# A change to a kernel

A Trainium2 kernel in raw Bass. Each change is traced through the code before it is run; then its result is given, and at the end why.

## The inputs

From the reference program:

~~~python
kernel_name = 'mk_decoder_preln_d1_seqx_r4_6ab490'
~~~

The reference program's inputs, by name, type and shape:

~~~text
x: float32 [8, 256, 512]
ctx_2048: float32 [8, 256, 512]
L0_attn_w_qkv: float32 [1536, 512]
L0_attn_w_out: float32 [512, 512]
L0_xattn_encoding: float32 [2, 1, 1, 512, 16]
L0_xattn_Wq: float32 [256, 256]
L0_xattn_bq: float32 [256]
L0_xattn_Wk: float32 [256, 256]
L0_xattn_bk: float32 [256]
L0_xattn_Wv: float32 [256, 256]
L0_xattn_bv: float32 [256]
L0_xattn_Wm: float32 [256, 256]
L0_xattn_bm: float32 [256]
L0_ffn_Wg: float32 [16, 512]
L0_ffn_W1: float32 [16, 352, 512]
L0_ffn_W3: float32 [16, 352, 512]
L0_ffn_W2: float32 [16, 512, 352]
L0_ffn_Ws1: float32 [704, 512]
L0_ffn_Ws3: float32 [704, 512]
L0_ffn_Ws2: float32 [512, 704]
~~~

## The kernel

This version passes the check below. Parts that the changes do not touch are left out, as marked.

~~~python
import numpy as np
import concourse.bass as bass
from concourse import mybir
from contextlib import ExitStack
P = 128
B, S, D = 8, 256, 512
T = B * S
NT = T // P
H = 16
G = 512
DC = D // P
HD = D // H
CH = S
CC = CH // P
XHD = CH // H
E, GR, EG = 16, 4, 4
TOPK, TOPK_G = 4, 2
SH = 2
EA = E + SH
I = 352
IC = (I + P - 1) // P
IP = IC * P
I_ROWS = [min(P, I - c * P) for c in range(IC)]
EW = 2 * DC * I
WC = EW + IC * D
# ... lines 26 to 28 left out
TILES = 2 * ((MAX_TILES + 1) // 2) + 4
OWNER = 16
CLEARS = 3
CT = -(-TILES // (CLEARS * T // G))
SPARE = TILES - T * TOPK // P
# ... lines 34 to 46 left out
class Chain:
    def __init__(self, engine, sem, per_round=0, turn=0):
        self.engine, self.sem, self.n = engine, sem, 0
# ... lines 50 to 54 left out
    def then_wait(self, instruction):
        self.engine.wait_ge(self.sem, self(instruction))
# ... lines 57 to 63 left out
def layer_norm(nc, name, x_sb, xn, ident, rows=None, source=None, before=lambda block: None, after=lambda block: None):
    with ExitStack() as ctx:
        sb = lambda n, s, d: ctx.enter_context(nc.sbuf_tensor(f"{name}_{n}", s, d))
        sem = lambda n: ctx.enter_context(nc.semaphore(f"{name}_{n}"))
# ... lines 68 to 72 left out
        pair = sb("pair", [P, 4, 2, D], F16)
# ... lines 74 to 78 left out
        block = ctx.enter_context(nc.Block())
        @block.sync
        def _(sp):
            if source is not None:
                for q in range(4):
                    sp.dma_start(x_sb[:, 4 * q:4 * q + 4, :],
                                 source[4 * q:4 * q + 4].rearrange("t p d -> p t d")).then_inc(loaded[q], 16)
        before(block)
        @block.vector
        def _(dve):
# ... lines 89 to 97 left out
            nc.vector.tensor_scalar(std[:, :], moments[:, :, 1], EPS, None, ALU.add).then_inc(moments_ready, 1)
            dve.wait_ge(std_ready, 1)
            link.then_wait(nc.vector.reciprocal(rstd[:, :], std[:, :]))
            def normalise(t):
                if t >= 4:
                    dve.wait_ge(low_ready, t - 3)
                nc.vector.tensor_scalar(norm[:, t % 4, :], x_sb[:, t, :], moments[:, t, 0:1], rstd[:, t:t + 1],
                                        ALU.subtract, ALU.mult).then_inc(norm_ready, 1)
            def keep_rows(t):
                dve.wait_ge(low_ready, t + 1)
                nc.vector.tensor_copy(rows[:, t, :, :], pair[:, t % 4, :, :]).then_inc(row_kept, 1)
            normalise(0)
            normalise(1)
            for t in range(NT):
# ... lines 112 to 114 left out
                nc.vector.tensor_tensor(pair[:, t % 4, 1, :], norm[:, t % 4, :], pair[:, t % 4, 0, :],
                                        ALU.subtract).then_inc(low_ready, 1)
# ... lines 117 to 121 left out
        def _(act):
            act.wait_ge(moments_ready, 1)
            nc.scalar.activation(std[:, :], std[:, :], ACT.Sqrt).then_inc(std_ready, 1)
            def keep(t):
                act.wait_ge(turn_ready, t + 1)
                nc.scalar.activation(
                    xn[:, :, :, t * P:(t + 1) * P].rearrange("p h c n -> p (h c) n"),
                    turned[:, t % 4, :, :, :].rearrange("p h c n -> p (h c) n"), ACT.Copy).then_inc(stored, 1)
            for t in range(NT):
                act.wait_ge(norm_ready, t + 1)
                if t >= 4:
                    act.wait_ge(turn_ready, t - 3)
                    if rows is not None:
                        act.wait_ge(row_kept, t - 3)
                nc.scalar.activation(pair[:, t % 4, 0, :], norm[:, t % 4, :], ACT.Copy).then_inc(high_ready, 1)
                if t >= 2:
                    keep(t - 2)
            keep(NT - 2)
            keep(NT - 1)
        @block.tensor
        def _(pe):
            for t in range(NT):
                pe.wait_ge(low_ready, t + 1)
                if t >= 4:
                    pe.wait_ge(stored, t - 3)
                for h in range(2):
                    for c in range(DC):
                        last = nc.tensor.transpose(turned[:, t % 4, h, c, :],
                                                   pair[:, t % 4, h, c * P:(c + 1) * P], ident[:, :])
                last.then_inc(turn_ready, 1)
        after(block)
class WeightSplit:
# ... lines 154 to 159 left out
    def __call__(self, jobs, block=None):
# ... lines 161 to 167 left out
    def programs(self, block, jobs, arrived, done):
        nc, loaded, high_ready, low_ready = self.nc, self.loaded, self.high_ready, self.low_ready
        @block.sync
        def _(sp):
            for n, (dram, raw, _pair) in enumerate(jobs):
                sp.dma_start(raw, dram).then_inc(loaded[n], 16)
        @block.scalar
        def _(act):
            for n, (_dram, raw, pair) in enumerate(jobs):
                act.wait_ge(loaded[n], arrived[n])
                nc.scalar.activation(pair[0], raw, ACT.Copy).then_inc(high_ready, 1)
        @block.gpsimd
        def _(pool):
            for n, (_dram, raw, pair) in enumerate(jobs):
                pool.wait_ge(high_ready, done + n + 1)
                nc.gpsimd.tensor_tensor(pair[1], raw, pair[0], ALU.subtract).then_inc(low_ready, 1)
def self_attention(nc, split, x_sb, ident, x_dram, wqkv_dram, wout_dram, slot_rows, slot_outs, cleared):
    SCALE = float(HD) ** -0.5
    with ExitStack() as ctx:
        sb = lambda n, s, d: ctx.enter_context(nc.sbuf_tensor(f"sa_{n}", s, d))
        pb = lambda n, s, d: ctx.enter_context(nc.psum_tensor(f"sa_{n}", s, d))
        sem = lambda n: ctx.enter_context(nc.semaphore(f"sa_{n}"))
        w = sb("w", [P, 2, DC, 3 * D], F16)
        wo = sb("wo", [P, 2, DC, D], F16)
        xn = sb("xn", [P, 2, DC, T], F16)
# ... lines 193 to 197 left out
        with ExitStack() as raws:
            raw = raws.enter_context(nc.sbuf_tensor("sa_raw", [P, DC, 3 * D], F32))
            rawo = raws.enter_context(nc.sbuf_tensor("sa_rawo", [P, DC, D], F32))
            jobs = [(wqkv_dram.rearrange("(c p) e -> p c e", p=P)[:, c], raw[:, c, :],
# ... lines 202 to 235 left out
            def _(pool):
                nc.gpsimd.memset(mask4[:, :, :], 0.0).then_inc(made, 1)
                nc.gpsimd.memset(mask2[:, :, :, :], 0.0).then_inc(made, 1)
                nc.gpsimd.memset(maskt[:, :, :], 0.0).then_inc(made, 1)
                nc.gpsimd.memset(identb[:, :], 0.0).then_inc(made, 1)
                nc.gpsimd.memset(ones[:, :], 1.0).then_inc(made_f, 1)
                nc.gpsimd.memset(zeros[:, :], 0.0).then_inc(made_f, 1)
                pool.wait_ge(made, 4)
                nc.gpsimd.affine_select(out=mask4[:, :, :], in_=mask4[:, :, :], compare_op=ALU.is_ge, fill=MASKED,
                                        base=0, pattern=[[0, 4], [-1, P]], channel_multiplier=1).then_inc(made_f, 1)
                nc.gpsimd.affine_select(out=mask2[:, :, 1, :], in_=mask2[:, :, 1, :], compare_op=ALU.is_ge, fill=MASKED,
                                        base=0, pattern=[[0, 2], [-1, P]], channel_multiplier=1).then_inc(made_f, 1)
                nc.gpsimd.affine_select(out=maskt[:, 0:3:2, :], in_=maskt[:, 0:3:2, :], compare_op=ALU.is_ge, fill=MASKED,
                                        base=0, pattern=[[0, 2], [1, P]], channel_multiplier=-1).then_inc(made_f, 1)
                nc.gpsimd.affine_select(out=identb[:, :], in_=identb[:, :], compare_op=ALU.not_equal, fill=1.0,
                                        base=0, pattern=[[-1, P]], channel_multiplier=1).then_inc(made_f, 1)
            @block.vector
            def _(dve):
                nc.vector.memset(ks[PB:PR, :, :], 1.0).then_inc(made_f, 1)
        block = ctx.enter_context(nc.Block())
# ... lines 256 to 339 left out
        def _(dve):
            dve.sem_inc(proj_free, 2)
            dve.sem_inc(norm_done, 1)
            with dve.Fori(0, T // G) as g:
                link = Chain(dve, dve_chain, DVE_LINKS, g)
                for u in range(2 * DC):
                    dve.wait_ge(high_ready, 2 * DC * g + u + 1)
                    nc.vector.tensor_tensor(qk[:, 1, u, :], proj[:, u % 2, :], qk[:, 0, u, :],
                                            ALU.subtract).then_inc(proj_free, 1)
# ... lines 349 to 365 left out
                link.then_wait(nc.vector.tensor_scalar(nmf[:, :, :], mx[:, :, :], -1.0, M_CLAMP, ALU.mult, ALU.min))
                nc.vector.tensor_scalar(nm[:, :, :], nmf[:, :, :], -M_CLAMP, None, ALU.max).then_inc(neg_ready, 1)
                for hq in range(4):
# ... lines 369 to 375 left out
                    nc.vector.tensor_tensor(yf[:, hq % 2, :], values, rden[:, :], ALU.mult).then_inc(norm_done, 1)
                for t in range(4):
                    dve.wait_ge(proj_done, UNITS * g + 12 + t + 1)
                    nc.vector.tensor_tensor(x_sb[:, 4 * g + t, :], proj[:, t % 2, :], x_sb[:, 4 * g + t, :],
                                            ALU.add).then_inc(proj_free, 1)
                assert link.n == DVE_LINKS
        @block.scalar
        def _(act):
            with act.Fori(0, T // G) as g:
                for u in range(2 * DC):
                    act.wait_ge(proj_done, UNITS * g + u + 1)
                    nc.scalar.activation(qk[:, 0, u, :], proj[:, u % 2, :], ACT.Copy).then_inc(high_ready, 1)
                act.wait_ge(mt_done, g + 1)
                nc.scalar.activation(mt[:, :], pv[0:H, 0:G // 2].bitcast(F16), ACT.Copy).then_inc(mt_ready, 1)
                def high(hq):
                    act.wait_ge(norm_done, 4 * g + hq + 2)
                    nc.scalar.activation(yt[:, 0, hq, :], yf[:, hq % 2, :], ACT.Copy).then_inc(y_high, 1)
                for p in range(PAIRS):
                    act.wait_ge(st_done, PAIRS * g + p + 1)
                    if p >= 4:
                        act.wait_ge(pv_done, 8 * g + p // 2 - 1)
                    nc.scalar.activation(pt[:, p % 4, :, 0:3 * P], sc[:, 2 * (p % 2):2 * (p % 2) + 2, 0:3 * P],
                                         ACT.Exp, scale=SCALE).then_inc(exp_done, 1)
                    if p % 4 == 3 and p > 3:
                        high(p // 4 - 1)
                high(3)
        @block.gpsimd
        def _(pool):
            with pool.Fori(0, T // G) as g:
                for hq in range(4):
                    pool.wait_ge(y_high, 4 * g + hq + 1)
                    nc.gpsimd.tensor_tensor(yt[:, 1, hq, :], yf[:, hq % 2, :], yt[:, 0, hq, :],
                                            ALU.subtract).then_inc(y_low, 1)
            pool.wait_ge(cleared, 16 * (CLEARS + 1) * T // G)
        @block.sync
        def _(sp):
            with sp.Fori(0, T // G) as g:
# ... lines 413 to 426 left out
                ).then_inc(cleared, 16)
                for k in range(CLEARS):
                    zero(slot_rows[bass.ds((g * CLEARS + k) * CT * P, CT * P)], zeros[:, :])
                share = SPARE // (T // G)
# ... lines 431 to 433 left out
def row_moments(nc, name, x_sb, mean, rstd):
    with ExitStack() as ctx:
        sb = lambda n, s, d: ctx.enter_context(nc.sbuf_tensor(f"{name}_{n}", s, d))
        sem = lambda n: ctx.enter_context(nc.semaphore(f"{name}_{n}"))
# ... lines 438 to 441 left out
        block = ctx.enter_context(nc.Block())
        @block.vector
        def _(dve):
            link = Chain(dve, dve_chain)
            for t in range(NT):
                link(nc.vector.bn_stats(stats[:, t, :], x_sb[:, t, :]))
            dve.wait_ge(dve_chain, NT)
            for t in range(NT):
                link(nc.vector.bn_aggr(moments[:, t, :], stats[:, t, :]))
            dve.wait_ge(dve_chain, 2 * NT)
            nc.vector.tensor_scalar(std[:, :], moments[:, :, 1], EPS, None, ALU.add).then_inc(moments_ready, 1)
            link(nc.vector.tensor_copy(mean[:, :], moments[:, :, 0]))
            dve.wait_ge(std_ready, 1)
            nc.vector.reciprocal(rstd[:, :], std[:, :])
        @block.scalar
        def _(act):
            act.wait_ge(moments_ready, 1)
            nc.scalar.activation(std[:, :], std[:, :], ACT.Sqrt).then_inc(std_ready, 1)
def cross_attention(nc, split, x_sb, ctx_dram, enc_dram, w_dram, b_dram, bv_dram, wm_dram, bm_dram, we_dram, we_pairs):
# ... lines 461 to 467 left out
    with ExitStack() as ctx:
        sb = lambda n, s, d: ctx.enter_context(nc.sbuf_tensor(f"ca_{n}", s, d))
        pb = lambda n, s, d: ctx.enter_context(nc.psum_tensor(f"ca_{n}", s, d))
        sem = lambda n: ctx.enter_context(nc.semaphore(f"ca_{n}"))
        w = sb("w", [P, 2, 3, CC, CH], F16)
        wm = sb("wm", [P, 2, 4, CH], F16)
        with ExitStack() as raws:
            raw = raws.enter_context(nc.sbuf_tensor("ca_raw", [P, 3, CC, CH], F32))
            rawm = raws.enter_context(nc.sbuf_tensor("ca_rawm", [P, 4, CH], F32))
            jobs = [(w_dram.rearrange("s (c p) e -> p s c e", p=P), raw[:, :, :, :], (w[:, 0], w[:, 1])),
# ... lines 478 to 483 left out
        xn = sb("xn", [P, 2, CC, G], F16)
# ... lines 485 to 529 left out
        w_loaded, w_stored = [sem(f"w_loaded{k}") for k in range(3)], [sem(f"w_stored{k}") for k in range(2)]
        w_high, w_low = sem("w_high"), sem("w_low")
        PRE_LINKS, DVE_LINKS = 1, 8
        with nc.Block() as block:
            @block.sync
            def _(sp):
                for f in range(2):
                    for j in range(8):
                        sp.dma_start(freq[j * XHD:(j + 1) * XHD, f, :], enc_dram[f]).then_inc(loads, 16)
                sp.dma_start(bqk[:, :], b_dram).then_inc(loads, 16)
                sp.dma_start(bm[:, :], bm_dram).then_inc(loads, 16)
                sp.dma_start(bv[:, :, :].rearrange("p h d -> p (h d)"), bv_dram).then_inc(loads, 16)
                sp.wait_ge(loads, 16 * 19)
            @block.gpsimd
            def _(pool):
                nc.gpsimd.memset(identh[:, :], 0.0).then_inc(made, 1)
                nc.gpsimd.memset(va[:, :, :, :], 1.0).then_inc(signed, 1)
                nc.gpsimd.memset(quot[:, :, :], 0.0).then_inc(signed, 1)
                pool.wait_ge(made, 1)
                nc.gpsimd.affine_select(out=identh[:, :], in_=identh[:, :], compare_op=ALU.not_equal, fill=1.0,
                                        base=0, pattern=[[-1, P]], channel_multiplier=1).then_inc(signed, 1)
                nc.gpsimd.iota(signi[:, :], pattern=[[0, 1]], base=0, channel_multiplier=1).then_inc(made, 1)
            @block.vector
            def _(dve):
                one_pair = float(np.array([1, 1], np.float16).view(np.float32)[0])
                for tile, rows, value in ((qs, PB, 0.0), (ks, PR, one_pair)):
                    nc.vector.memset(tile[4 * XHD:rows, :, :, :].rearrange("p s h n -> p (s h n)").bitcast(F32), value
                                     ).then_inc(signed, 1)
                dve.wait_ge(made, 2)
                nc.vector.tensor_scalar(signi[:, :], signi[:, :], 1, None, ALU.bitwise_and).then_inc(made, 1)
                dve.wait_ge(made, 3)
                nc.vector.tensor_scalar(sign[:, :], signi[:, :], 2.0, -1.0, ALU.mult, ALU.add).then_inc(made, 1)
                dve.wait_ge(made, 4)
                dve.wait_ge(loads, 16 * 19)
                nc.vector.tensor_scalar(freq[:, 1, :], freq[:, 1, :], sign[:, 0:1], None, ALU.mult).then_inc(made, 1)
        block = ctx.enter_context(nc.Block())
# ... lines 566 to 577 left out
        def _(pe):
            def turn(b, s, attend, maxima, projects, _pairs):
# ... lines 580 to 666 left out
        def _(dve):
            dve.sem_inc(turned_out, VR)
            dve.sem_inc(res_done, 2)
            def normalise(j, c):
                nc.vector.tensor_scalar(norm[:, j, :], x_sb[:, 2 * c + j, :], mean[:, bass.ds(2 * c + j, 1)],
                                        rstd[:, bass.ds(2 * c + j, 1)], ALU.subtract, ALU.mult).then_inc(norm_ready, 1)
            for j in range(CC):
                normalise(j, 0)
            def turn(b, s, attend, maxima, projects, pairs):
                c, e, f = b + 1, b + 2, b + 3
                link = Chain(dve, dve_chain, DVE_LINKS, b)
                def swap(u):
# ... lines 679 to 684 left out
                    nc.vector.tensor_tensor(rf[:, :], rf[:, :], freq[:, 1, :], ALU.mult).then_inc(swapped, 1)
                def add(u):
                    dve.wait_ge(swapped, 8 * e + 2 * u + 2)
                    dve.wait_ge(cosed, 4 * e + u + 1)
                    nc.vector.tensor_tensor(tf[:, u, :], tf[:, u, :], rf[:, :], ALU.add).then_inc(rotated, 1)
# ... lines 690 to 729 left out
                if maxima:
                    for kt in range(4):
                        dve.wait_ge(v_done, 4 * c + kt + 1)
                        nc.vector.tensor_tensor(va[:, kt, :, 0:XHD],
                                                proj[:, kt % 2, 0:CH].rearrange("p (h d) -> p h d", h=H), bv[:, :, :],
                                                ALU.add).then_inc(v_out, 1)
                if attend:
                    for oc in range(2):
                        dve.wait_ge(out_done, 2 * b + oc + 1)
                        nc.vector.scalar_tensor_tensor(x_sb[:, 2 * b + oc, :], proj[:, oc, :], bm[:, oc:oc + 1],
                                                       x_sb[:, 2 * b + oc, :], ALU.add, ALU.add).then_inc(res_done, 1)
# ... lines 741 to 743 left out
        def _(act):
            def split_piece(b, m):
                n = PIECES[m % NP][1]
                act.wait_ge(w_loaded[m % 3], 16 * (WP // 3 * b + m // 3 + 1))
                act.wait_ge(w_stored[m % 2], 16 * (WP // 2 * b + m // 2 + 1))
                nc.scalar.activation(wpair[:, m % 2, 0, 0:n], wraw[:, m % 3, 0:n], ACT.Copy).then_inc(w_high, 1)
            def x_high_part(j, c):
                act.wait_ge(norm_ready, 2 * c + j + 1)
                nc.scalar.activation(xn[:, 0, j, :], norm[:, j, :], ACT.Copy).then_inc(x_high, 1)
# ... lines 753 to 762 left out
            def turn(b, s, attend, maxima, projects, pairs):
# ... lines 764 to 803 left out
        def _(pool):
            def c_low_part(f, parity):
                pool.wait_ge(c_high, f + 1)
                nc.gpsimd.tensor_tensor(cx[:, parity, 1, :, :], rawc[:, :, :], cx[:, parity, 0, :, :],
                                        ALU.subtract).then_inc(c_low, 1)
            def x_low_part(j, f):
                pool.wait_ge(x_high, 2 * f + j + 1)
                nc.gpsimd.tensor_tensor(xn[:, 1, j, :], norm[:, j, :], xn[:, 0, j, :], ALU.subtract).then_inc(x_low, 1)
# ... lines 812 to 815 left out
            def turn(b, s, attend, maxima, projects, pairs):
                e, f = b + 2, b + 3
                def y_low_part(hq):
                    pool.wait_ge(y_high, 4 * b + hq + 1)
                    nc.gpsimd.tensor_tensor(yt[:, 1, hq, :], yf[:, hq % 2, :], yt[:, 0, hq, :],
                                            ALU.subtract).then_inc(y_low, 1)
                for qd in range(QUADS):
                    if attend and qd % 4 == 1 and qd > 4:
                        y_low_part(qd // 4 - 1)
                    if attend and qd >= FIRST_PIECE:
# ... lines 826 to 828 left out
                        nc.gpsimd.tensor_tensor(wpair[:, m % 2, 1, 0:n], wraw[:, m % 3, 0:n],
                                                wpair[:, m % 2, 0, 0:n], ALU.subtract).then_inc(w_low, 1)
                    if projects and qd in SWAP:
                        u = SWAP[qd]
                        pool.wait_ge(swapped, 8 * e + 2 * u + 1)
                        nc.gpsimd.tensor_tensor(tf[:, u, :], tf[:, u, :], freq[:, 0, :], ALU.mult).then_inc(cosed, 1)
                    if projects and qd in LOW:
                        u = LOW[qd]
                        pool.wait_ge(high_ready, 4 * e + u + 1)
                        nc.gpsimd.tensor_tensor(qk[:, 1, u, :], tf[:, u, :], qk[:, 0, u, :],
                                                ALU.subtract).then_inc(low_ready, 1)
# ... lines 840 to 848 left out
        def _(sp):
# ... lines 850 to 852 left out
            def load_piece(b, m):
                at, n = PIECES[m % NP]
                sp.dma_start(wraw[:, m % 3, 0:n], we_dram[2 * b + m // NP, :, at:at + n]).then_inc(w_loaded[m % 3], 16)
# ... lines 856 to 862 left out
            def turn(b, s, attend, maxima, projects, pairs):
# ... lines 864 to 897 left out
            all_turns(sp, turn)
            for k in range(2):
                sp.wait_ge(w_stored[k], 16 * (WP // 2 * B + 1))
                sp.wait_ge(w_loaded[k], 16 * (WP // 3 * B + 1))
class SharedExpert:
    ROUNDS = T // G
    HIDDEN = T // G * IC
    def __init__(self, nc, ctx, name, expert, xn, we_dram, sems, turn, beside):
        self.nc, self.xn, self.turn = nc, xn, turn
        self.units, self.tiles = turn * self.HIDDEN, turn * NT
        sb = lambda n, s, d: ctx.enter_context(nc.sbuf_tensor(f"{name}_{n}", s, d))
        pb = lambda n, s, d: ctx.enter_context(nc.psum_tensor(f"{name}_{n}", s, d))
        pair = sb("pair", [P, 2, WC], F16)
        halves = [(0, EW), (EW, WC)]
        with nc.sbuf_tensor(f"{name}_raw", [P, WC], F32) as raw:
            beside([(we_dram[expert, :, a:b], raw[:, a:b], (pair[:, 0, a:b], pair[:, 1, a:b])) for a, b in halves])
        self.up = pair[:, :, 0:EW].rearrange("p h (c j i) -> p h c j i", c=DC, j=2)
        self.down = pair[:, :, EW:WC].rearrange("p h (c d) -> p h c d", c=IC)
        self.gate = sb("gate", [P, 2, G], F32)
        self.lin = sb("lin", [P, 2, G], F32)
        self.hf = sb("hf", [P, 2, G], F32)
        self.ht = sb("ht", [P, 2, 2, IC, G], F16)
        self.ab = pb("ab", [P, 2, 2, G], F32)
        self.yp = pb("yp", [P, 2, D], F32)
        self.ab_done, self.lin_done, self.h_done, self.h_high, self.h_low, self.y_done, self.added = sems
    @staticmethod
    def semaphores(nc, ctx):
        return [ctx.enter_context(nc.semaphore(f"sh_{n}"))
                for n in ("ab_done", "lin_done", "h_done", "h_high", "h_low", "y_done", "added")]
    def tensor(self, pe, between=lambda g: None):
        nc = self.nc
        if self.turn == 0:
            pe.sem_inc(self.lin_done, 2)
        def hidden(g):
            for c in range(IC):
                n, rows = g * IC + c, I_ROWS[c]
                pe.wait_ge(self.lin_done, self.units + n + 1)
                for j in range(2):
                    last = split_product(nc, self.ab[0:rows, n % 2, j, :],
                                         lambda a, d: self.up[:, a, d, j, c * P:c * P + rows],
                                         lambda b, d: self.xn[:, b, d, g * G:(g + 1) * G], DC)
                last.then_inc(self.ab_done, 1)
        hidden(0)
        for g in range(self.ROUNDS):
            if g + 1 < self.ROUNDS:
                hidden(g + 1)
            between(g)
            pe.wait_ge(self.h_low, self.units + (g + 1) * IC)
            for t in range(4):
                n = 4 * g + t
                if n >= 2:
                    pe.wait_ge(self.added, self.tiles + n - 1)
                split_product(nc, self.yp[:, n % 2, :],
                              lambda a, c: self.ht[0:I_ROWS[c], g % 2, a, c, t * P:(t + 1) * P],
                              lambda b, c: self.down[0:I_ROWS[c], b, c, :], IC).then_inc(self.y_done, 1)
    def scalar(self, act):
        nc = self.nc
        for n in range(self.HIDDEN):
            g, c, rows, k = n // IC, n % IC, I_ROWS[n % IC], n % 2
            act.wait_ge(self.ab_done, self.units + n + 1)
            if n >= 2:
                act.wait_ge(self.h_done, self.units + n - 1)
            nc.scalar.activation(self.gate[0:rows, k, :], self.ab[0:rows, k, 0, :], ACT.Silu)
            nc.scalar.activation(self.lin[0:rows, k, :], self.ab[0:rows, k, 1, :], ACT.Copy).then_inc(self.lin_done, 1)
            act.wait_ge(self.h_done, self.units + n + 1)
            if g >= 2:
# ... lines 964 to 980 stand in the diff
                                     ALU.add).then_inc(self.added, 1)
def route_and_share(nc, split, sems, ident, x_sb, xn, rows, route, wg_dram, we_dram, slot_rows, cleared):
    with ExitStack() as ctx:
        sb = lambda n, s, d: ctx.enter_context(nc.sbuf_tensor(f"ro_{n}", s, d))
        pb = lambda n, s, d: ctx.enter_context(nc.psum_tensor(f"ro_{n}", s, d))
        sem = lambda n: ctx.enter_context(nc.semaphore(f"ro_{n}"))
        raw = sb("raw", [P, DC, E], F32)
# ... lines 988 to 991 left out
        shared = SharedExpert(nc, ctx, "sh0", E, xn, we_dram, sems, 0, normalise)
# ... lines 993 to 1001 left out
        before = sb("before", [P, E, E], BF16)
# ... lines 1003 to 1009 left out
        tiles = sb("tiles", [P, E], F32)
        ends = sb("ends", [P, E], F32)
        base = sb("base", [P, E], F32)
        ones = sb("ones", [P, E], F32)
        slot1 = sb("slot1", [P, NT, E], F32)
        top = sb("top", [P, NT, 8], F32)
        hit = sb("hit", [P, NT, E], F32)
        tile_no = sb("tile_no", [1, TILES], F32)
        passed = sb("passed", [1, TILES, E], F32)
        owner = sb("owner", [1, TILES], F32)
# ... lines 1020 to 1025 stand in the diff
        def _(pool):
            nc.gpsimd.memset(before[:, :, :], 1.0).then_inc(made, 1)
            nc.gpsimd.memset(earlier[:, :], 1.0).then_inc(made, 1)
            nc.gpsimd.memset(every[:, :], 1.0).then_inc(made, 1)
            nc.gpsimd.iota(tile_no[:, :], pattern=[[1, TILES]], base=0, channel_multiplier=0,
                           allow_small_or_imprecise_dtypes=True).then_inc(made, 1)
            pool.wait_ge(made, 4)
            nc.gpsimd.affine_select(out=before[:, :, :], in_=before[:, :, :], compare_op=ALU.is_gt, fill=0.0,
                                    base=0, pattern=[[1, E], [-1, E]], channel_multiplier=0).then_inc(made, 1)
# ... lines 1035 to 1053 stand in the diff
            for t in range(NT):
                last = split_product(nc, logits[:, t, :], lambda a, c: xn[:, a, c, t * P:(t + 1) * P],
                                     lambda b, c: wg[:, b, c, :], DC)
            last.then_inc(logits_ready, 1)
            def between(g):
                if g != 0:
                    return
                pe.wait_ge(masks_ready, 1)
                flat = chosen16[:, :, :].rearrange("p t e -> p (t e)")
                nc.tensor.matmul(places[:, 0, :, :].rearrange("p t e -> p (t e)"), earlier[:, :], flat,
                                 start=True, stop=True)
                nc.tensor.matmul(places[:, 1, :, :].rearrange("p t e -> p (t e)"), every[:, :], flat,
                                 start=True, stop=True).then_inc(placed, 1)
            shared.tensor(pe, between)
        @block.vector
        def _(dve):
# ... lines 1070 to 1075 left out
            nc.vector.tensor_tensor(lg[:, :, :], logits[:, :, :], bc, ALU.subtract).then_inc(shifted, 1)
# ... lines 1077 to 1114 left out
            step(nc.vector.tensor_scalar(base[:, :], base[:, :], float(P), 1.0, ALU.mult, ALU.add))
            step(nc.vector.tensor_tensor(slot1[:, :, :], places[:, 0, :, :], tile_base[:, 0:NT, :], ALU.add))
            step(nc.vector.tensor_tensor(slot1[:, :, :], slot1[:, :, :],
                                         base[:, :].rearrange("p (o e) -> p o e", o=1).to_broadcast([P, NT, E]), ALU.add))
            step(nc.vector.tensor_tensor(slot1[:, :, :], slot1[:, :, :], chosen[:, :, :], ALU.mult))
            for t in range(NT):
                link(nc.vector.max(top[:, t, :], slot1[:, t, :]))
# ... lines 1122 to 1127 stand in the diff
                step(nc.vector.tensor_tensor(hit[:, :, :], slot1[:, :, :], tk, ALU.is_equal))
                step(nc.vector.tensor_tensor(hit[:, :, :], hit[:, :, :], s[:, :, :], ALU.mult))
                step(nc.vector.reduce_sum(route["weight"][:, :, k], hit[:, :, :], AX.X))
            step(nc.vector.tensor_copy(route["ends"][:, :], ends[0:1, :]))
            step(nc.vector.tensor_tensor(
                passed[:, :, :], tile_no[:, :].rearrange("p (t o) -> p t o", o=1).to_broadcast([1, TILES, E]),
                ends[0:1, :].rearrange("p (o e) -> p o e", o=1).to_broadcast([1, TILES, E]), ALU.is_ge))
            step(nc.vector.reduce_sum(owner[:, :], passed[:, :, :], AX.X))
            step(nc.vector.tensor_scalar(owner[:, :], owner[:, :], float(E - 1), None, ALU.min))
            step(nc.vector.scalar_tensor_tensor(packed[:, 0:TILES - 2], owner[:, 2:TILES], float(OWNER),
                                                owner[:, 1:TILES - 1], ALU.mult, ALU.add))
            step(nc.vector.scalar_tensor_tensor(packed[:, 0:TILES - 2], packed[:, 0:TILES - 2], float(OWNER),
                                                owner[:, 0:TILES - 2], ALU.mult, ALU.add))
# ... lines 1141 to 1154 stand in the diff
        sem = lambda n: ctx.enter_context(nc.semaphore(f"re_{n}"))
        w = sb("w", [P, 2, 2, WC], F16)
        up = w[:, :, :, 0:EW].rearrange("p s h (c j i) -> p s h c j i", c=DC, j=2)
        down = w[:, :, :, EW:WC].rearrange("p s h (c d) -> p s h c d", c=IC)
        xr = sb("xr", [P, 2, 2 * D], F16)
        xt = sb("xt", [P, 2, 2 * DC, P], F16)
        gate = sb("gate", [P, 2, I], F32)
        hf = sb("hf", [P, 2, I], F32)
        hp = sb("hp", [P, 2, 2, I], F16)
        ht = sb("ht", [P, 2, 2 * IC, P], F16)
        ys = sb("ys", [P, 2, D], F32)
        waited = sb("waited", [P, 4], F32)
        ab = pb("ab", [P, 2, 2, G], F32)
# ... lines 1168 to 1174 stand in the diff
        h_high, h_low, h_turned, ht_ready, y_done, ys_ready, clean = (
            sem("h_high"), sem("h_low"), sem("h_turned"), sem("ht_ready"), sem("y_done"), sem("ys_ready"), sem("clean"))
        block = ctx.enter_context(nc.Block())
        def turns(engine):
            return engine.value_load(route["pairs"][0:1, 0:1], min_val=1, max_val=(TILES - 4) // 2)
        @block.sync
        def _(sp):
            def load(e, slot):
                sp.dma_start(w[:, slot, :, :], we_pairs[e]).then_inc(w_loaded, 16)
# ... lines 1184 to 1189 stand in the diff
                    done = sp.value_load(route["ends"][0:1, bass.ds(2 * i + k - 2, 1)], min_val=0, max_val=TILES)
# ... lines 1191 to 1196 stand in the diff
            pe.sem_inc(h_ready, 1)
            def turn_rows(s, bank_free, arrived):
                pe.wait_ge(x_loaded[s], arrived)
                if bank_free is not None:
                    pe.wait_ge(xt_ready, bank_free)
                for c in range(2 * DC):
                    last = nc.tensor.transpose(xt_ps[:, c, :], xr[:, s, c * P:(c + 1) * P], ident[:, :])
                last.then_inc(x_turned, 1)
            def hidden(s, slot, arrived, tile):
                pe.wait_ge(w_loaded, arrived)
# ... lines 1207 to 1212 left out
                last.then_inc(ab_done, 1)
            def turn_hidden(s, tile):
                pe.wait_ge(h_low, tile + 1)
# ... lines 1216 to 1221 left out
            def output(s, slot, tile):
# ... lines 1223 to 1227 left out
                ).then_inc(y_done, 1)
# ... lines 1229 to 1235 left out
            pe.wait_ge(w_loaded, arrival_of(owners, 0))
# ... lines 1237 to 1241 left out
            last.then_inc(ab_done, 1)
# ... lines 1243 to 1254 left out
        def _(act):
# ... lines 1256 to 1267 left out
            with act.Fori(0, n) as i:
                for s in range(2):
                    tile = 2 * i + s
                    act.wait_ge(ab_done, tile + 1)
                    nc.scalar.activation(gate[:, s, :], ab[:, s, 0, 0:I], ACT.Silu).then_inc(gate_ready, 1)
                    act.wait_ge(h_ready, tile + 2)
                    nc.scalar.activation(hp[:, s, 0, :], hf[:, s, :], ACT.Copy).then_inc(h_high, 1)
# ... lines 1275 to 1280 left out
        def _(dve):
# ... lines 1282 to 1287 left out
            with dve.Fori(0, n) as i:
                for s in range(2):
                    tile = 2 * i + s
                    dve.wait_ge(gate_ready, tile + 1)
                    nc.vector.tensor_tensor(hf[:, s, :], ab[:, s, 1, 0:I], gate[:, s, :], ALU.mult).then_inc(h_ready, 1)
                    dve.wait_ge(h_high, tile + 1)
                    nc.vector.tensor_tensor(hp[:, s, 1, :], hf[:, s, :], hp[:, s, 0, :], ALU.subtract).then_inc(h_low, 1)
                    dve.wait_ge(h_turned, tile + 1)
                    dve.wait_ge(y_done, tile + 1)
                    nc.vector.tensor_copy(ht[:, s, :, :], ht_ps[:, 0:2 * IC, :]).then_inc(ht_ready, 1)
                    dve.wait_ge(y_done, tile + 3)
                    dve.wait_ge(y_stored[s], 16 * i + 16)
                    nc.vector.tensor_copy(ys[:, s, :], yp[:, s, :]).then_inc(ys_ready, 1)
            for s in range(2):
                dve.wait_ge(y_stored[s], 16 * n + 16)
# ... lines 1303 to 1314 stand in the diff
        fetches = [(t, k) for t in range(NT) for k in range(TOPK)]
# ... lines 1316 to 1334 stand in the diff
        @block.scalar
        def _(act):
# ... lines 1337 to 1355 stand in the diff
                sp.wait_ge(used, TOPK * (t + 4))
                sp.wait_ge(shared.added, shared.tiles + t + 4)
                sp.dma_start(out_dram[t:t + 4].rearrange("t p d -> p t d"), x_sb[:, t:t + 4, :]).then_inc(stored, 16)
            sp.wait_ge(stored, 16 * (NT // 4))
def decoder_block(nc, a):
    with ExitStack() as ctx:
        sb = lambda n, s, d: ctx.enter_context(nc.sbuf_tensor(n, s, d))
        x_sb = sb("x_sb", [P, NT, D], F32)
        ident = sb("ident", [P, P], F16)
        made = ctx.enter_context(nc.semaphore("ident_made"))
        split = WeightSplit(nc, ctx)
        cleared = ctx.enter_context(nc.semaphore("cleared"))
        we_pairs = nc.dram_tensor("we_pairs", (E, P, 2, WC), F16).ap()
        slot_rows = nc.dram_tensor("slot_rows", (TILES * P, 2 * D), F16).ap()
        slot_outs = nc.dram_tensor("slot_outs", (TILES * P, D), F32).ap()
        with nc.Block() as block:
            @block.gpsimd
            def _(pool):
                nc.gpsimd.memset(ident[:, :], 0.0).then_inc(made, 1)
                pool.wait_ge(made, 1)
                nc.gpsimd.affine_select(out=ident[:, :], in_=ident[:, :], compare_op=ALU.not_equal, fill=1.0,
                                        base=0, pattern=[[-1, P]], channel_multiplier=1).then_inc(made, 1)
        self_attention(nc, split, x_sb, ident, a["x"], a["wqkv"], a["wout"], slot_rows, slot_outs, cleared)
        cross_attention(nc, split, x_sb, a["ctx"], a["enc"], a["wx"], a["bx"], a["bv"], a["wm"], a["bm"], a["we"], we_pairs)
        with ExitStack() as ffn:
            sf = lambda n, s, d: ffn.enter_context(nc.sbuf_tensor(n, s, d))
            xn = sf("fx_xn", [P, 2, DC, T], F16)
            sems = SharedExpert.semaphores(nc, ffn)
            route = {
                "index": sf("fx_index", [P, NT, TOPK], I32),
                "weight": sf("fx_weight", [P, NT, TOPK], F32),
                "owners": sf("fx_owners", [1, TILES], I32),
                "ends": sf("fx_ends", [1, E], I32),
                "pairs": sf("fx_pairs", [1, 1], I32),
# ... lines 1390 to 1397 stand in the diff
    pad = lambda m, axis: np.concatenate(
        [m, np.zeros([IP - I if n == axis else s for n, s in enumerate(m.shape)], m.dtype)], axis)
    wx = np.stack([heads(get(f"L0_xattn_W{s}")).T for s in "qkv"])
    bx = np.concatenate([heads(get(f"L0_xattn_b{s}")).reshape(CC, P) for s in "qk"]).T
    wm = np.zeros((4, P, CH), np.float32)
    wm.reshape(4, 4, 2, XHD, CH)[:, :, 0] = heads(get("L0_xattn_Wm").T).reshape(4, 4, XHD, CH)
    both = lambda routed, shared: np.concatenate([routed, shared.reshape(SH, I, D)])
# ... lines 1405 to 1435 left out
~~~

## The check

Each version is built for the chip and then run in the instruction-level simulator with its race detector on. The run must end, and the outputs must be finite and agree with the reference within bounds. A version can fail by a data race, a semaphore race, a deadlock, NaN or inf, wrong values, a read of memory that it has not written, or a refusal by the build. The simulator fills memory that was never written with NaN and refuses most reads of bytes that still belong to an earlier tile. The race detector takes semaphore waits and drains, with what follows from them, as order. Queue order serves between TensorE's matmuls and transposes, except in the row-tile case below; on another engine it does not order a compute instruction's write after an earlier compute instruction's read, whatever the distance. It also counts as data races, when nothing orders them, two engines on one PSUM bank and 32-partition quadrant, reads included; two matmuls from different row tiles of one tiling mode into one bank and quadrant; and two Pool instructions in which different Q7 cores both read or both write the same 16 partitions, the cores being counted from each operand's start partition. A wait on an engine's compute instruction covers its earlier compute instructions. Most reads of SBUF or PSUM bytes last written under another tensor's name are refused, padding included.

## Change 1, to the kernel above

~~~diff
--- before.py
+++ after.py
@@ -964,17 +964,18 @@
                 act.wait_ge(self.y_done, self.tiles + 4 * (g - 1))
             nc.scalar.activation(self.ht[0:rows, g % 2, 0, c, :], self.hf[0:rows, k, :], ACT.Copy
                                  ).then_inc(self.h_high, 1)
-    def gpsimd(self, pool, between):
-        nc = self.nc
-        for n in range(self.HIDDEN):
-            g, c, rows, k = n // IC, n % IC, I_ROWS[n % IC], n % 2
-            pool.wait_ge(self.lin_done, self.units + n + 3)
-            nc.gpsimd.tensor_tensor(self.hf[0:rows, k, :], self.gate[0:rows, k, :], self.lin[0:rows, k, :],
-                                    ALU.mult).then_inc(self.h_done, 1)
-            pool.wait_ge(self.h_high, self.units + n + 1)
-            nc.gpsimd.tensor_tensor(self.ht[0:rows, g % 2, 1, c, :], self.hf[0:rows, k, :],
-                                    self.ht[0:rows, g % 2, 0, c, :], ALU.subtract).then_inc(self.h_low, 1)
-            between(n)
+    def product(self, engine, compute, n):
+        rows, k = I_ROWS[n % IC], n % 2
+        engine.wait_ge(self.lin_done, self.units + n + 3)
+        if n >= 2:
+            engine.wait_ge(self.h_low, self.units + n - 1)
+        compute.tensor_tensor(self.hf[0:rows, k, :], self.gate[0:rows, k, :], self.lin[0:rows, k, :],
+                              ALU.mult).then_inc(self.h_done, 1)
+    def low_part(self, engine, compute, n):
+        g, c, rows, k = n // IC, n % IC, I_ROWS[n % IC], n % 2
+        engine.wait_ge(self.h_high, self.units + n + 1)
+        compute.tensor_tensor(self.ht[0:rows, g % 2, 1, c, :], self.hf[0:rows, k, :],
+                              self.ht[0:rows, g % 2, 0, c, :], ALU.subtract).then_inc(self.h_low, 1)
     def add(self, dve, x_sb, tile):
         dve.wait_ge(self.y_done, self.tiles + tile + 1)
         self.nc.vector.tensor_tensor(x_sb[:, tile, :], self.yp[:, tile % 2, :], x_sb[:, tile, :],
@@ -1020,6 +1021,7 @@
         packed = sb("packed", [1, TILES], F32)
         made, logits_ready, shifted, exped, chain = (
             sem("made"), sem("logits_ready"), sem("shifted"), sem("exped"), sem("chain"))
+        BY_POOL = 2 * IC
         masks_ready, placed, routed, sent = sem("masks_ready"), sem("placed"), sem("routed"), sem("sent")
         block = ctx.enter_context(nc.Block())
         @block.gpsimd
@@ -1035,19 +1037,14 @@
             nc.gpsimd.affine_select(out=earlier[:, :], in_=earlier[:, :], compare_op=ALU.is_gt, fill=0.0,
                                     base=0, pattern=[[1, P]], channel_multiplier=-1).then_inc(made, 1)
             sends = [(t, k) for t in range(NT) for k in range(TOPK)]
-            FIRST = 5
-            def between(n):
-                if n < FIRST:
-                    return
-                if n == FIRST:
-                    pool.wait_ge(routed, 1)
-                    pool.wait_ge(cleared, 16 * (CLEARS + 1) * T // G)
-                share = -(-len(sends) // (SharedExpert.HIDDEN - FIRST))
-                for t, k in sends[(n - FIRST) * share:(n - FIRST + 1) * share]:
-                    nc.gpsimd.indirect_dma_start(
-                        out=slot_rows, out_offset=bass.IndirectOffsetOnAxis(ap=route["index"][:, t, k:k + 1], axis=0),
-                        in_=rows[:, t, :, :].rearrange("p h d -> p (h d)"), in_offset=None).then_inc(sent, 16)
-            shared.gpsimd(pool, between)
+            for n in range(BY_POOL):
+                shared.product(pool, nc.gpsimd, n)
+                shared.low_part(pool, nc.gpsimd, n)
+            pool.wait_ge(routed, 1)
+            for t, k in sends:
+                nc.gpsimd.indirect_dma_start(
+                    out=slot_rows, out_offset=bass.IndirectOffsetOnAxis(ap=route["index"][:, t, k:k + 1], axis=0),
+                    in_=rows[:, t, :, :].rearrange("p h d -> p (h d)"), in_offset=None).then_inc(sent, 16)
             pool.wait_ge(sent, 16 * len(sends))
         @block.tensor
         def _(pe):
@@ -1122,6 +1119,8 @@
             dve.wait_ge(chain, link.n)
             step(nc.vector.tensor_scalar(route["index"][:, :, :], top[:, :, 0:TOPK], -1.0, None, ALU.add))
             nc.vector.memset(hit[:, :, :], 0.0).then_inc(routed, 1)
+            for t in range(4):
+                shared.add(dve, x_sb, t)
             dve.wait_ge(routed, 1)
             for k in range(TOPK):
                 tk = top[:, :, k:k + 1].to_broadcast([P, NT, E])
@@ -1141,14 +1140,18 @@
             step(nc.vector.tensor_copy(route["owners"][:, 0:TILES - 2], packed[:, 0:TILES - 2]))
             step(nc.vector.tensor_scalar(route["pairs"][:, :], ends[0:1, E - 1:E], 1.0, None, ALU.add))
             step(nc.vector.tensor_scalar(route["pairs"][:, :], route["pairs"][:, :], 1, None, ALU.arith_shift_right))
-            for t in range(NT):
-                shared.add(dve, x_sb, t)
+            for g in range(1, shared.ROUNDS):
+                for n in range(g * IC + IC, min(g * IC + 2 * IC, shared.HIDDEN)):
+                    shared.product(dve, nc.vector, n)
+                    shared.low_part(dve, nc.vector, n)
+                for t in range(4 * g, 4 * g + 4):
+                    shared.add(dve, x_sb, t)
         @block.scalar
         def _(act):
             act.wait_ge(shifted, 1)
             nc.scalar.activation(s[:, :, :], lg[:, :, :], ACT.Exp).then_inc(exped, 1)
             shared.scalar(act)
-def routed_experts(nc, ident, route, we_pairs, slot_rows, slot_outs):
+def routed_experts(nc, ident, route, we_pairs, slot_rows, slot_outs, jobs):
     with ExitStack() as ctx:
         sb = lambda n, s, d: ctx.enter_context(nc.sbuf_tensor(f"re_{n}", s, d))
         pb = lambda n, s, d: ctx.enter_context(nc.psum_tensor(f"re_{n}", s, d))
@@ -1168,7 +1171,7 @@
         xt_ps = pb("xt_ps", [P, 2 * DC, P], F16)
         ht_ps = pb("ht_ps", [P, 2 * DC, P], F16)
         yp = pb("yp", [P, 2, D], F32)
-        w_loaded = sem("w_loaded")
+        w_loaded, jobs_loaded, jobs_done = sem("w_loaded"), sem("jobs_loaded"), sem("jobs_done")
         x_loaded, y_stored = [sem("x_loaded0"), sem("x_loaded1")], [sem("y_stored0"), sem("y_stored1")]
         x_turned, xt_ready, ab_done, gate_ready, h_ready = (
             sem("x_turned"), sem("xt_ready"), sem("ab_done"), sem("gate_ready"), sem("h_ready"))
@@ -1184,6 +1187,8 @@
             load(0, 0)
             sp.wait_ge(w_loaded, 16)
             load(1, 1)
+            for dram, raw, _pair in jobs:
+                sp.dma_start(raw, dram).then_inc(jobs_loaded, 16)
             with sp.Fori(1, E // 2) as i:
                 for k in range(2):
                     sp.wait_ge(w_loaded, 32 * i + 16 * k)
@@ -1191,6 +1196,13 @@
                     sp.wait_ge(y_done, done + 2)
                     load(2 * i + k, k)
             sp.wait_ge(w_loaded, 16 * E)
+        @block.gpsimd
+        def _(pool):
+            pool.wait_ge(jobs_loaded, 16 * len(jobs))
+            for n, (_dram, raw, pair) in enumerate(jobs):
+                nc.gpsimd.tensor_copy(pair[0], raw).then_inc(jobs_done, 1)
+                pool.wait_ge(jobs_done, n + 1)
+                nc.gpsimd.tensor_tensor(pair[1], raw, pair[0], ALU.subtract)
         @block.tensor
         def _(pe):
             pe.sem_inc(y_done, 2)
@@ -1303,12 +1315,12 @@
                 nc.vector.memset(waited[:, 2 * s:2 * s + 1], 0.0)
                 dve.wait_ge(x_loaded[s], 16 * n + 32)
                 nc.vector.memset(waited[:, 2 * s + 1:2 * s + 2], 0.0)
-def combine_and_share(nc, split, sems, x_sb, xn, route, we_dram, slot_outs, out_dram):
-    RING = 4
+def combine_and_share(nc, sems, x_sb, xn, route, we_dram, slot_outs, out_dram, routed):
+    RING = 8
     with ExitStack() as ctx:
         sb = lambda n, s, d: ctx.enter_context(nc.sbuf_tensor(f"co_{n}", s, d))
         sem = lambda n: ctx.enter_context(nc.semaphore(f"co_{n}"))
-        shared = SharedExpert(nc, ctx, "sh1", E + 1, xn, we_dram, sems, 1, split)
+        shared = SharedExpert(nc, ctx, "sh1", E + 1, xn, we_dram, sems, 1, routed)
         yg = sb("yg", [P, RING, D], F32)
         fetched = [sem(f"fetched{r}") for r in range(RING)]
         used, ready, stored = sem("used"), sem("ready"), sem("stored")
@@ -1316,19 +1328,13 @@
         block = ctx.enter_context(nc.Block())
         @block.gpsimd
         def _(pool):
-            def fetch(m):
-                t, k = fetches[m]
+            for m, (t, k) in enumerate(fetches):
                 if m >= RING:
                     pool.wait_ge(used, m - RING + 1)
                 nc.gpsimd.indirect_dma_start(
                     out=yg[:, m % RING, :], out_offset=None, in_=slot_outs,
                     in_offset=bass.IndirectOffsetOnAxis(ap=route["index"][:, t, k:k + 1], axis=0)
                 ).then_inc(fetched[m % RING], 16)
-            def between(n):
-                share = -(-len(fetches) // SharedExpert.HIDDEN)
-                for m in range(n * share, min((n + 1) * share, len(fetches))):
-                    fetch(m)
-            shared.gpsimd(pool, between)
         @block.tensor
         def _(pe):
             shared.tensor(pe)
@@ -1337,19 +1343,27 @@
             shared.scalar(act)
         @block.vector
         def _(dve):
-            def combine(t):
-                for k in range(TOPK):
-                    m = TOPK * t + k
+            def combine(count):
+                for m in order[:count]:
+                    t, k = fetches[m]
                     dve.wait_ge(fetched[m % RING], 16 * (m // RING + 1))
                     nc.vector.scalar_tensor_tensor(x_sb[:, t, :], yg[:, m % RING, :], route["weight"][:, t, k:k + 1],
                                                    x_sb[:, t, :], ALU.mult, ALU.add).then_inc(used, 1)
                     dve.wait_ge(used, m + 1)
-            for t in range(4):
-                combine(t)
-            for t in range(NT):
-                shared.add(dve, x_sb, t)
-                if t + 4 < NT:
-                    combine(t + 4)
+                del order[:count]
+            order = list(range(len(fetches)))
+            for g in range(shared.ROUNDS + 1):
+                for n in range(g * IC, min(g * IC + IC, shared.HIDDEN)):
+                    shared.product(dve, nc.vector, n)
+                    combine(3)
+                    shared.low_part(dve, nc.vector, n)
+                    combine(2)
+                if g >= 1:
+                    for t in range(4 * g - 4, 4 * g):
+                        dve.wait_ge(used, len(fetches) - len(order))
+                        shared.add(dve, x_sb, t)
+                        dve.wait_ge(shared.added, shared.tiles + t + 1)
+            combine(len(order))
         @block.sync
         def _(sp):
             for t in range(0, NT, 4):
@@ -1390,8 +1404,8 @@
             }
             with nc.sbuf_tensor("fx_rows", [P, NT, 2, D], F16) as rows:
                 route_and_share(nc, split, sems, ident, x_sb, xn, rows, route, a["wg"], a["we"], slot_rows, cleared)
-            routed_experts(nc, ident, route, we_pairs, slot_rows, slot_outs)
-            combine_and_share(nc, split, sems, x_sb, xn, route, a["we"], slot_outs, a["out"])
+            combine_and_share(nc, sems, x_sb, xn, route, a["we"], slot_outs, a["out"],
+                              lambda jobs: routed_experts(nc, ident, route, we_pairs, slot_rows, slot_outs, jobs))
 def laid_out(inputs):
     get = lambda k: np.asarray(inputs[k])
     heads = lambda m: m.reshape(XHD, H, *m.shape[1:]).swapaxes(0, 1).reshape(CH, *m.shape[1:])
~~~

### Trace

1. Hunks in order.
 - `SharedExpert.gpsimd` becomes `product` and `low_part`, called with either engine. Semaphores: `lin_done`, `h_done`, `h_high`, `h_low`. Buffers: `gate`, `lin`, `hf`, `ht`. New wait: `h_low >= units + n - 1` for n >= 2.
 - `route_and_share`, Pool: n = 0..BY_POOL-1, then all sends; the `cleared` wait goes.
 - `route_and_share`, DVE: adds of tiles 0..3 move up behind `routed`; the later units and adds follow the routing chain.
 - `routed_experts` gains `jobs`: SP loads, a Pool split, and the semaphores `jobs_loaded` and `jobs_done`.
 - `combine_and_share`: RING 8, Pool only fetches, DVE does every product and low part among the combines.
 - `decoder_block`: the routed experts run as `beside` of sh1.

2. Constants. I = 352 gives IC = 3 and I_ROWS = 128, 128, 96. T = 2048 and G = 512 give ROUNDS = 4 and HIDDEN = 12; NT = 16 and BY_POOL = 6. Pool takes n = 0..5. The DVE loop `range(g * IC + IC, min(g * IC + 2 * IC, shared.HIDDEN))` gives 6..8 for g = 1, 9..11 for g = 2 and nothing for g = 3. All twelve units are covered once.

3. Does the removed `cleared` wait leave the scatters unordered after the zeroing? Self-attention's Pool program ends with `pool.wait_ge(cleared, 16 * (CLEARS + 1) * T // G)`, the same total, on the same engine and earlier. Closed by that line.

4. Can route hang? PE does hidden(0), hidden(1), the place matmuls, then waits `h_low >= 3`. Units 0..5 therefore have their `ab_done` before `masks_ready` is needed. DVE adds 0..3 need `y_done` 1..4, which need Pool's first three low parts and the adds themselves. ACT at n = 6 (g = 2) waits `y_done >= 4`, which is available. DVE then does 6..8, adds 4..7; ACT at n = 9 waits `y_done >= 8`, which PE reaches with `h_low >= 6` and those adds. PE runs hidden(3) before waiting for `h_low >= 9`. No cycle.

5. Is the data order inside one unit sound on DVE? `product(n)` waits `lin_done >= n + 3`; `lin_done` starts at 2 and the Silu write precedes the `lin` copy on ACT, so both inputs are covered. `low_part(n)` waits `h_high`, and ACT's copy waited for `h_done`, so its read of `hf` follows the write. `ht[..., g % 2, 1, ...]` for g >= 2 follows ACT's `y_done` wait through `h_high`. The operands start at partition 0, so there is no quadrant mismatch. Closed.

6. Two engines now increment `h_done` and `h_low`. Are the increments ordered at the handover from Pool n = 5 to DVE n = 6?
 `h_done`: DVE product(6) waits `lin_done >= 9`, made by ACT at n = 6, after ACT at n = 5 waited `h_done >= 6`. Pool's sixth increment therefore precedes DVE's seventh. Closed for `h_done`.

7. `h_low` at the same place. Pool's sixth increment comes from low_part(5), which starts after `h_high >= 6`. DVE product(6) waits `h_low >= 5` only, that is, Pool's low_part(4). DVE low_part(6) waits `h_high >= 7`. ACT reaches that after its own n = 5 copy, `ab_done` 7, `h_done` 7 and `y_done >= 4`. PE's first four outputs needed `h_low >= 3`. None of these waits follows low_part(5)'s completion.
 Could another Pool signal cover it? After low_part(5) Pool increments only `sent`, which starts after `routed` and is waited on by Pool alone in the printed lines. DVE's remaining code after `routed` waits on `chain`, its own `routed` and the shared semaphores. So DVE's increment from low_part(6) and Pool's from low_part(5) are unordered.

8. Which waits can that swap reach? DVE product(7) does `engine.wait_ge(self.h_low, self.units + n - 1)`, that is `h_low >= 6`. Pool 0..5 gives 6; Pool 0..4 plus DVE's own unit 6 also gives 6. Either set of increments meets the wait. PE at g = 1 also waits `h_low >= 6` before reading `ht` of units 3..5, and DVE's unit 6 does not wait for that PE wait: `y_done` 4 comes from round 0. PE's value 6 can thus be met without unit 5's low part.

9. Consequence in memory: product(7) writes `hf[:, 1, :]`, the slot low_part(5) reads on Pool; PE would read `ht[:, 1, 1, 2, :]` that Pool still writes. In time Pool is likely far ahead, since DVE is in the routing chain. Values may well come out right; the ordering still is not proved by any wait. The earlier code had one engine making all `h_low` increments, so this is new.

10. The later waits repair themselves: `h_low >= 7` for n = 8 needs seven increments, and with DVE having made 6 and 7 by then, Pool 0..4 plus those two also make 7. PE's `h_low >= 9` for round 2 needs all of 0..8, unless DVE has reached 9. The ambiguity spreads past one wait.

11. `routed_experts` jobs. Two loads on one `jobs_loaded`, waited for at 32, the full sum. Pool's copy is waited on by `jobs_done >= n + 1` before the subtract reads `pair[0]`. All SBUF operands, starting at partition 0. The raw (17,408 bytes) and sh1 pair (17,408 bytes) add to about 55 KiB of listed `re_` tiles, 32 KiB of `x_sb` and 32 KiB of `xn`, well below the usable ≈208 KiB per partition that the Trainium skill's SBUF page gives. sh1's PSUM is allocated after `beside` returns. Clean in the printed lines.

12. `combine_and_share`. DVE alone increments `h_low` and `h_done` now, and PE's and ACT's thresholds offset by units = 12 match. Ring: m = 8 waits `used >= 1`; `fetched[m % 8]` has one DMA in flight. Combines: 5 per unit, 60 by n = 11, and the last `combine` takes 4. `add` is fenced by `used` before and `added` after. `ys` output waits use totals. No fault found.

13. Weighing. The handover in route is the only open place: the waits for `h_low >= 6` can be met by different increments from Pool and DVE, whatever the actual timing. The memory conflict in step 9 follows from the same gap and would be reported as a data race if the semaphore check did not speak first. The forecast is a semaphore race on `sh_h_low`.

Verdict before the run: it fails with a semaphore race (chance of passing: 14 in 100).

### Result

The version failed with a semaphore race.

~~~text
SemaphoreRace: DVE (I-11895) increments semaphore 193:sh_h_low from 6 to 7 and is not ordered after PE (I-11522)'s wait for it >= 6, which can be met by Pool (I-10864) (incremented it to 6) and also by this update: on hardware the wait may pass after either.
~~~

## Trying a fix

Step 7 found it: low_part(6) is DVE (I-11895), raising `sh_h_low` from 6 to 7, unordered after low_part(5), Pool (I-10864), whose sixth increment PE (I-11522) counts. DVE must see all BY_POOL increments before its first unit; one wait before the loop does that.

~~~diff
--- before.py
+++ after.py
@@ -1141,4 +1141,5 @@
             step(nc.vector.tensor_scalar(route["pairs"][:, :], ends[0:1, E - 1:E], 1.0, None, ALU.add))
             step(nc.vector.tensor_scalar(route["pairs"][:, :], route["pairs"][:, :], 1, None, ALU.arith_shift_right))
+            dve.wait_ge(shared.h_low, BY_POOL)
             for g in range(1, shared.ROUNDS):
                 for n in range(g * IC + IC, min(g * IC + 2 * IC, shared.HIDDEN)):
~~~

Before the new wait only Pool raises `h_low`, so 6 means units 0..5 are complete and every DVE increment follows them. PE's wait for 6 and product(7)'s wait then have one meaning, and the `hf` and `ht` conflicts close too. No cycle appears: Pool's six units need only hidden(0), hidden(1) and ACT, and no DVE unit. The remaining risk is a hidden fault in the reworked combine or the `jobs` block. Chance of passing: 85 in 100.

The patched version passed the check.

The run bears out the cause: the fault is cured (not run on a chip). "all BY_POOL increments before its first unit" asks too much: only low_part(6)'s increment must follow them. The wait gives up an overlap of product(6) with low_part(5), so it could stand just before low_part(6). "need only hidden(0), hidden(1) and ACT" is false: ACT first waits for `shifted`, which DVE raises before its units.

## Why change 1 failed

The rule behind the message is this: when a wait can be met by more than one engine's increment, an increment that it did not count must be ordered after the wait, or after the increments that it counted.

Before the change Pool alone raised `h_low`, so its twelve low parts were counted in its own order.

A chip could be harmed, by the code: PE may read unit 5's low half before Pool has written it. Pool would have to lag, so it is likely rare.

The trace in hindsight. The forecast was right. Step 7 decided it (`h_low >= 5` does not cover `low_part(5)`), and step 8 named PE's wait for 6.

Step 10 is false in "The later waits repair themselves": its own count, Pool 0..4 plus DVE's 6 and 7, also makes 7. Step 11's "about 55 KiB" of `re_` tiles is 58,640 bytes, about 57.3 KiB; the fit is unaffected. Step 12's "`ys` output waits use totals" is false: that store reads `x_sb`, and `ys` belongs to `routed_experts`.

Step 9's "Pool is likely far ahead" is a guess about time. Its overwrite of `hf` by `product(7)` is closed in the patched version, where 6 on `h_low` can come from Pool alone. The failing result settles the PE wait only.

To carry over. When work counted on one semaphore is divided between two engines, check at the handover that the second engine's first increment is ordered after the first engine's last one or after every wait that could count either; a count alone does not say which engine supplied it.
